# A change to a kernel

A Trainium2 kernel in raw Bass. Each change is traced through the code before it is run; then its result is given, and at the end why.

## The inputs

From the reference program:

~~~python
kernel_name = 'mk_gnn_resnorm_d4_gnn_r8_4827f5'
~~~

The reference program's inputs, by name, type and shape:

~~~text
x: float32 [1250, 768]
src: int32 [20000]
dst: int32 [20000]
edge_type_34: int32 [20000]
edge_weight1: float32 [20000, 1]
L0_gnn_W_ah: float32 [768, 768]
L0_gnn_b_ah: float32 [768]
L0_gnn_W0: float32 [768, 768]
L0_gnn_a_src0: float32 [4, 192]
L0_gnn_a_dst0: float32 [4, 192]
L0_gnn_b0: float32 [768]
L0_gnn_W1: float32 [768, 768]
L0_gnn_a_src1: float32 [4, 192]
L0_gnn_a_dst1: float32 [4, 192]
L0_gnn_b1: float32 [768]
L0_gnn_W2: float32 [768, 768]
L0_gnn_a_src2: float32 [4, 192]
L0_gnn_a_dst2: float32 [4, 192]
L0_gnn_b2: float32 [768]
L0_gnn_W_out: float32 [2304, 768]
L0_gnn_b_out: float32 [768]
L1_gnn_W: float32 [768, 768]
L1_gnn_b: float32 [768]
L2_gnn_W: float32 [64, 64]
L2_gnn_attn_l: float32 [1, 12, 64]
L2_gnn_attn_r: float32 [1, 12, 64]
L2_gnn_W_res: float32 [64, 64]
L3_gnn_W_rel: float32 [34, 768, 768]
L3_gnn_W_root: float32 [768, 768]
L3_gnn_b_rgcn: float32 [768]
L3_gnn_W_gcn: float32 [768, 768]
L3_gnn_b_gcn: float32 [768]
~~~

## The kernel

This version passes the check below. Parts that the changes do not touch are left out, as marked.

~~~python
from contextlib import ExitStack, contextmanager
import concourse.bass as bass
from concourse import mybir
F32 = mybir.dt.float32
F32R = mybir.dt.float32r
BF16 = mybir.dt.bfloat16
I32 = mybir.dt.int32
U16 = mybir.dt.uint16
ALU = mybir.AluOpType
ACT = mybir.ActivationFunctionType
AX = mybir.AxisListType.X
P = 128
N = 1250
NT = (N + P - 1) // P
NP = NT * P
D = 768
KC = D // P
HALF = D // 2
E = 20000
EP, ET = 125, 160
R = 34
RT = (E + R * (P - 1)) // P + 1
# ... lines 23 to 29 left out
EPS_LN = 1e-5
TINY = 1e-16
WORK = 5 * KC * D
WAYS = 8
class Steps:
    def __init__(self, eng, sem, carrier=None):
        self.eng, self.sem, self.base, self.k, self.carrier = eng, sem, 0, 0, carrier
    def __call__(self, ins):
        ins.then_inc(self.sem, 1)
        self.k += 1
        self.eng.wait_ge(self.sem, self.base + self.k)
    def count(self, ins):
        ins.then_inc(self.sem, 1)
        self.k += 1
    def wait(self):
        self.eng.wait_ge(self.sem, self.base + self.k)
    def carry(self):
        self.eng.sem_inc(self.carrier, 1)
    @contextmanager
    def loop(self, times, per):
        start = self.base + self.k
        with self.eng.Fori(0, times) as i:
            self.base, self.k = start + i * per, 0
            yield i
            assert self.k == per, (self.k, per)
        self.base, self.k = start + times * per, 0
def build(nc, a, out):
    ctx = ExitStack()
    with ctx:
        def sb(name, shape, dt=F32):
            return ctx.enter_context(nc.sbuf_tensor(name, shape, dt))
        def sem(name):
            return ctx.enter_context(nc.semaphore(name))
        def dram(name, shape, dt=F32):
            return nc.dram_tensor(name, shape, dt, kind="Internal").ap()
        xa_d = dram("xa_d", (NP, D))
        h_d = [dram(f"feat{l}_d", (NP, D + 4)) for l in range(3)]
        gat_d = [dram(f"gat{l}_d", (NP, D)) for l in range(3)]
# ... lines 68 to 74 stand in the diff
        relrec_d = dram("relrec_d", (P * RT, 2), I32)
        dstrec_d = dram("dstrec_d", (P * BT, REC))
        inv_d = dram("inv_d", (NP * R, 1))
        lrow_d = dram("lrow_d", (24 * NT, P))
        shift_d = dram("shift_d", (12, 3, NP), BF16)
        cnt = sb("cnt", [P, NT * NP], U16)
        ct = sb("ct", [P, NT * CW], U16)
        ident = sb("ident", [P, P])
# ... lines 83 to 89 left out
        end_rel = sb("end_rel", [1, R + 2], I32)
# ... lines 91 to 94 left out
        with nc.sbuf_tensor("mask1", [P, NT * NP], BF16) as mask1, nc.sbuf_tensor("work", [P, WORK], F32) as work, \
             nc.sbuf_tensor("hbuf", [P, NT * (D + 12)], F32) as hbuf:
            pass
        with nc.sbuf_tensor("xsplit7", [P, 8 * D], F32R) as xsplit7:
# ... lines 99 to 102 left out
        wplain = sb("wplain", [P, KC * D])
        hsplit = sb("hsplit", [P, NT * (D + 12)], F32R)
        ps = ctx.enter_context(nc.psum_tensor("ps", [P, 8, 512], F32))
# ... lines 106 to 109 left out
        mask2v = ct[:, :].bitcast(BF16).rearrange("p (j n) -> p j n", j=NT)
        drec3 = drec[:, :].rearrange("p (k c) -> p k c", c=REC)
        class Carve:
            def __init__(self, region, size):
                self.region, self.size, self.at = region, size, 0
            def __call__(self, n, dt=F32, parts=P):
                w = n if dt in (F32, I32) else (n + 1) // 2
                v = self.region[0:parts, self.at:self.at + w]
                self.at += w
                assert self.at <= self.size, self.at
                return v if dt is F32 else v.bitcast(dt)
        def tile_rows(j):
            return N - j * P if isinstance(j, int) and j == NT - 1 else P
        def halves(v):
            return v.rearrange("p (a n) -> p a n", a=2)
        met = sem("met")
        meetings = {}
        def meet(eng):
            meetings[eng] = meetings.get(eng, 0) + 1
            eng.drain().then_inc(met, 1)
            eng.wait_ge(met, 5 * meetings[eng])
        dve_step, act_step, pool_step = sem("dve_step"), sem("act_step"), sem("pool_step")
        dve_carrier, pool_carrier = sem("dve_carrier"), sem("pool_carrier")
        dense_sems = {n: sem("dense_" + n) for n in ("w_in0", "w_in1", "turned", "taken", "product", "emptied")}
# ... lines 134 to 140 stand in the diff
                self.rows, self.w, self.K = rows, weights, len(rows)
                self.w_at, self.rows_at, self.xt_at = w_at, rows_at, xt_at
                self.bias, self.bias_at = bias, bias_at
                self.pick = f"w_in{dense_counts['stages'] % 2}"
                dense_counts["stages"] += 1
                self.w_in, self.rows_in = dense_sems[self.pick], dense_sems["rows_in"]
                self.turned = dense_sems["turned"]
                self.taken = dense_sems["taken"]
                self.product = dense_sems["product"]
# ... lines 150 to 156 stand in the diff
                self.all_products = dense_counts["product"]
            def weight(self, c):
                return self.w_at[c // KC][:, c % KC, :] if isinstance(self.w_at, list) else self.w_at[:, c, :]
            def load(self, sp, parts=None):
                for r in range(self.K) if parts is None else parts:
                    sp.dma_start(self.w_at[r] if isinstance(self.w_at, list) else self.w_at[:, r * KC:(r + 1) * KC, :],
                                 self.w[r].rearrange("(c p) n -> p c n", p=P)).then_inc(self.w_in, 16)
                if self.bias is not None and (parts is None or 1 in parts):
                    sp.dma_start(self.bias_at, self.bias.rearrange("(a n) -> a n", a=1)).then_inc(self.w_in, 16)
            def load_piece(self, sp, c):
                sp.dma_start(self.w_at[:, c, :], self.w[0][c * P:(c + 1) * P, :]).then_inc(self.w_in, 16)
            def stream_tile(self, sp, j, u, rows=None):
                n = rows or tile_rows(j)
                sp.wait_ge(self.turned, self.b["turned"] + self.K * (j + 1))
                for r in range(self.K):
                    sp.dma_start(self.rows_at[0:n, u, r, :], self.rows[r][bass.ds(j * P, n), :]).then_inc(self.rows_in[u], 16)
                if self.beside is not None:
                    sp.wait_ge(self.emptied, self.b["emptied"] + j + 1)
                    sp.dma_start(self.beside[1][0:n, u, :], self.beside[0][bass.ds(j * P, n), :]).then_inc(self.beside[2][u], 16)
# ... lines 176 to 185 left out
            def multiply(self, pe):
                K = self.K
                pe.wait_ge(self.turned, self.b["turned"] + 0)
                pe.wait_ge(self.product, self.b["product"])
                pe.sem_inc(self.turned, 2 * K)
                pe.sem_inc(self.product, 2)
                pe.wait_ge(self.w_in, self.b[self.pick] + 16 * (K * self.pieces + (self.bias is not None)))
                def turn(i, u, r):
                    q = K * u + r
                    if r == 0:
                        pe.wait_ge(self.rows_in[u], self.b["rows_in"] + 16 * K * (i + 1))
                    if K > 1 and q >= 2:
                        pe.wait_ge(self.taken, self.b["taken"] + 2 * K * i + q - 1)
                    for c in range(KC):
                        last = pe.transpose(ps[:, 2 * (q % 2) + c // 3, (c % 3) * P:(c % 3 + 1) * P],
                                            self.rows_at[:, u, r, c * P:(c + 1) * P], ident[:, :])
                    last.then_inc(self.turned, 1)
                def times(i, u):
                    j = 2 * i + u
                    pe.wait_ge(self.taken, self.b["taken"] + K * (j + 1))
                    pe.wait_ge(self.emptied, self.b["emptied"] + j + 1)
# ... lines 207 to 224 left out
                    last.then_inc(self.product, 1)
                if K == 1:
# ... lines 227 to 232 left out
                    for u in range(2):
                        times(NT // 2 - 1, u)
                else:
                    with pe.Fori(0, NT // 2) as i:
                        for u in range(2):
# ... lines 238 to 243 stand in the diff
                pe.sem_inc(self.turned, 2)
                pe.sem_inc(self.product, 2)
                def turn(j):
                    pe.wait_ge(self.rows_in[j % 2], self.b["rows_in"] + 16 * (j // 2 + 1))
                    for c in range(KC):
                        last = pe.transpose(ps[:, c // 3, (c % 3) * P:(c % 3 + 1) * P], self.rows_at[:, j % 2, 0, c * P:(c + 1) * P],
                                            ident[:, :])
                    last.then_inc(self.turned, 1)
                def times(j):
                    pe.wait_ge(self.emptied, self.b["emptied"] + j + 2)
                    for h in range(2):
                        o = ps[:, 2 + h, 0:HALF]
                        for c in range(KC):
                            last = pe.matmul(o, self.xt_at[:, j % 2, c, :], self.weight(c)[:, h * HALF:(h + 1) * HALF],
                                             start=(c == 0), stop=(c == KC - 1 and self.bias is None))
                        if self.bias is not None:
                            last = pe.matmul(o, ones[0:1, :], self.bias_at[:, h * HALF:(h + 1) * HALF], start=False, stop=True)
                    last.then_inc(self.product, 1)
                turn(0)
                pe.wait_ge(self.w_in, self.b[self.pick] + 16 * (1 + (self.bias is not None)))
                for j in range(NT):
                    pe.wait_ge(self.taken, self.b["taken"] + j + 1)
# ... lines 266 to 269 left out
            def take(self, act, i, u, col=None, step=None):
                K, j = self.K, 2 * i + u
                act.wait_ge(self.product, self.b["product"] + j + 1)
                for r in range(K):
                    q = K * u + r
                    act.wait_ge(self.turned, self.b["turned"] + 2 * K + 2 * K * i + q + 1)
                    if col is None:
                        ins = act.activation(self.xt_at[:, u, r * KC:(r + 1) * KC, :].rearrange("p (a b) n -> p a (b n)", a=2),
                                             ps[:, 0:2, 0:HALF] if self.single else ps[:, 2 * (q % 2):2 * (q % 2) + 2, 0:HALF], ACT.Copy)
                    else:
                        for c in range(KC):
                            ins = act.activation(self.xt_at[:, u, r * KC + c, :],
                                                 ps[:, 2 * (q % 2) + c // 3, (c % 3) * P:(c % 3 + 1) * P],
                                                 ACT.Relu, bias=col[:, r * KC + c:r * KC + c + 1])
                    if self.split is not None and col is None:
                        ins = act.activation(halves(self.split[2][:, u, :]), ps[:, 2 * (q % 2):2 * (q % 2) + 2, 0:HALF], ACT.Copy)
                    elif self.split is not None:
                        step(ins)
                        ins = act.activation(self.split[2][:, u, :], self.xt_at[:, u].rearrange("p c n -> p (c n)"), ACT.Copy)
                    ins.then_inc(self.taken, 1)
            def split_weights(self, v, step):
                whi, wlo, _, _, (s_w, _), n = self.split
                w = self.w_at.rearrange("p c n -> p (c n)")
                v.wait_ge(self.w_in, self.b[self.pick] + 16)
# ... lines 294 to 296 left out
            def low_rows(self, v, i, u):
                _, _, xhi, xlo, (_, s_x), n = self.split
                v.wait_ge(self.taken, self.b["taken"] + 2 * i + u + 1)
                v.wait_ge(self.product, self.b["product"] + 2 * i + u + 1)
                v.tensor_tensor(xlo[:, u, :], self.xt_at[:, u].rearrange("p c n -> p (c n)"), xhi[:, u, :].bitcast(F32), ALU.subtract)\
                 .then_inc(s_x, 1)
            def take_and_empty(self, act, loop, per, empty, before=None):
                for u in range(2):
                    self.take(act, 0, u)
                with loop(NT // 2 - 1, per) as i:
                    if before is not None:
                        before(i + 1)
                    for u in range(2):
                        empty(2 * i + u, u, i)
                        self.take(act, i + 1, u)
                for u in range(2):
                    empty(NT - 2 + u, u, NT // 2 - 1)
            def psum(self, u):
                if self.single:
                    return ps[:, 2:4, 0:HALF]
                return ps[:, 4 + 2 * u:6 + 2 * u, 0:HALF]
        norm_var, norm_root = sem("norm_var"), sem("norm_root")
        class Norm:
            used = 0
            def __init__(self):
                self.var, self.root = norm_var, norm_root
                self.b = NT * Norm.used
                Norm.used += 1
            def vector(self, v, step, z, j):
                st = small[:, 0:12].rearrange("p (a n) -> p a n", a=2)
                mv = small[:, 12:14]
                step.count(v.bn_stats(st[:, 0, :], z[:, 0:HALF]))
                step(v.bn_stats(st[:, 1, :], z[:, HALF:D]))
                step.carry()
                step(v.bn_aggr(mv, st))
                v.tensor_scalar(small[:, 14:15], mv[:, 1:2], EPS_LN, None, ALU.add).then_inc(self.var, 1)
                v.wait_ge(self.root, self.b + j + 1)
                step(v.reciprocal(small[:, 16:17], small[:, 15:16]))
                step(v.tensor_scalar(z, z, mv[:, 0:1], small[:, 16:17], ALU.subtract, ALU.mult))
            def scalar(self, act, j):
                act.wait_ge(self.var, self.b + j + 1)
                act.activation(small[:, 15:16], small[:, 14:15], ACT.Sqrt).then_inc(self.root, 1)
            VSTEPS = 5
# ... lines 340 to 459 left out
        def dve_phase1(v, step):
            v.wait_ge(s_edges, 48)
            v.wait_ge(s_const, 2)
            src, dst, typ = (edges[:, k, :] for k in range(3))
# ... lines 464 to 472 left out
            for g, b0, nb, _, _, _ in PREFIX:
                key = rec[:, :, 2] if g == 0 else fbuf[:, 1, :]
# ... lines 475 to 572 left out
        def scatter(g, which):
            before = 0 if which == 1 else 16 * (ET // WAYS)
# ... lines 575 to 667 left out
        def act_phase3(act):
            def row(j, u):
                act.wait_ge(s_cturn, j + 1)
                act.wait_ge(s_rused, j + 1)
                act.activation(crow[:, u, :], ct[:, bass.ds(j * CW, NP)], ACT.Copy).then_inc(s_row, 1)
            def turned(j, u):
# ... lines 674 to 688 left out
            act.activation(dinv[:, :], deg, ACT.Sqrt).then_inc(s_root, 1)
# ... lines 690 to 695 left out
        def act_lr_rows(act, n, lrt):
            act.wait_ge(att_sems[0][0], n)
            act.activation(lrt[0:12 * NT, :], ps[0:12 * NT, 7, 0:2 * P], ACT.Copy).then_inc(att_sems[0][1], 1)
# ... lines 699 to 709 left out
        class Attention:
            H, CUTS = 12, [(0, 418), (418, 834), (834, N)]
            AHEAD = NT
            def __init__(self, C, mask, columns, outs, isolated):
                self.C, self.mask, self.columns, self.outs, self.isolated = C, mask, columns, outs, isolated
                self.narrow = C < P
                self.banks = 2 if self.narrow else 5
# ... lines 717 to 722 stand in the diff
                self.Rb.append(cv(N))
                self.p = [cv(NP) for _ in range(3)]
                self.junk = cv(N)
                self.o = [cv(NT * C) for _ in range(2)]
                if self.narrow:
# ... lines 728 to 741 left out
                H, T = self.H, NT * self.H
# ... lines 743 to 751 left out
            def sp(self, sp):
                H = self.H
# ... lines 754 to 761 left out
                def features(h):
                    if self.narrow:
                        return
                    if h >= 3:
# ... lines 766 to 771 stand in the diff
                                 allow_slow_non_contiguous=True).then_inc(self.s_c_out, 16)
                    sp.wait_ge(self.s_c_out, self.at["c_out"] + 16 * (h + 1))
                    if h >= 2:
                        sp.wait_ge(self.s_add, self.at["add"] + 3 * NT * (h - 1))
# ... lines 776 to 784 left out
                for h in range(H):
                    if h + 3 < H:
                        l_row(h + 3)
                    if h + 1 < H:
# ... lines 789 to 795 stand in the diff
                    beside(h)
                    g.wait_ge(self.s_out, self.at["out"] + h + 1)
                    dram, h0 = self.outs[h]
                    g.dma_start(dram.rearrange("(j p) n -> p j n", p=P)[:, :, h0 * C:(h0 + 1) * C],
                                self.o[h % 2].rearrange("p (j c) -> p j c", j=NT)).then_inc(self.s_stored[h % 2], 16)
                for u in range(2):
                    g.wait_ge(self.s_stored[u], self.at["stored"] + 16 * (self.H // 2))
            def dve(self, v, step):
                H, C = self.H, self.C
# ... lines 805 to 817 left out
                def shifts(h):
# ... lines 819 to 832 left out
                    v.tensor_tensor(b[2], self.d, b[1], ALU.subtract).then_inc(self.s_c, 1)
                def weigh(q):
                    p = self.p[q % 3]
                    v.wait_ge(self.s_exp, self.at["exp"] + 3 * (q + 1))
                    v.scalar_tensor_tensor(p[:, 0:N], p[:, 0:N], 1.0, cnt3[:, q % NT, 0:N], ALU.min, ALU.mult).then_inc(self.s_p, 1)
                def evict(h):
                    if self.narrow:
# ... lines 840 to 846 stand in the diff
                    o = self.o[h % 2].rearrange("p (b t c) -> p b t c", b=self.banks, c=C)
                    step(v.tensor_scalar(den, acc[:, :, :, C], TINY, None, ALU.max if self.narrow else ALU.add))
                    step(v.reciprocal(self.den, self.den))
                    for b in range(self.banks):
                        ins = v.tensor_tensor(o[:, b], acc[:, b, :, 0:C], den[:, b].unsqueeze(2).to_broadcast([P, self.tpb, C]), ALU.mult)
                        ins.then_inc(self.s_free, 1)
                    v.wait_ge(self.s_free, self.at["free"] + self.banks * (h + 1))
                    v.sem_inc(self.s_out, 1)
# ... lines 855 to 862 left out
                late = 3 if self.narrow else 0
                for q in range(NT * H):
                    weigh(q)
# ... lines 866 to 872 stand in the diff
                    if q >= NT * H:
                        return [lambda: None] * 3
                    h, s = divmod(q, NT)
# ... lines 876 to 931 left out
            def act(self, act):
                H = self.H
                def relu(q, b):
# ... lines 935 to 943 left out
                    act.activation(ps[:, b, 0:c1 - c0], self.Rb[h % 2][:, c0:c1], ACT.Relu, bias=lr[:, col:col + 1]).then_inc(self.s_relu, 1)
                def exponent(q, b):
# ... lines 946 to 950 left out
                    act.wait_ge(self.s_add, self.at["add"] + 3 * q + b + 1)
                    act.activation(self.p[q % 3][:, c0:c1], ps[:, b, 0:c1 - c0], ACT.Exp, bias=self.l2[:, col:col + 1], scale=1.0 - SLOPE)\
                       .then_inc(self.s_exp, 1)
                def sums_out(h):
# ... lines 955 to 957 left out
                    for k, n0 in enumerate(range(0, NP, 512)):
                        n1 = min(NP, n0 + 512)
                        act.activation(self.flat[:, n0:n1], ps[0:self.C + 1, 3 + k, 0:n1 - n0], ACT.Copy).then_inc(self.s_flat, 1)
# ... lines 961 to 983 left out
        def store_tiles(g, step, ready, slots, dst, stored, before=0):
            def store(j, u):
                g.wait_ge(ready, before + j + 1)
                step.carry()
                n = tile_rows(j) if dst is out else P
                g.dma_start(dst[bass.ds(j * P, n), :], slots[0:n, u, :]).then_inc(stored[u], 16)
            with g.Fori(0, NT // 2 - 1) as i:
                for u in range(2):
                    store(2 * i + u, u)
            for u in range(2):
                store(NT - 2 + u, u)
            for u in range(2):
                g.wait_ge(stored[u], 8 * before + 16 * (NT // 2))
        def two(name):
            return [sem(f"{name}{u}") for u in range(2)]
# ... lines 999 to 1010 left out
        for l in range(3):
            whi4, wlo4 = (wsplit[:, (2 * (l % 2) + k) * KC * D:(2 * (l % 2) + k + 1) * KC * D] for k in range(2))
            W_OUT.append(Dense(f"wout{l}", [gat_d[l]], [a["L0_gnn_W_out"][l * D:(l + 1) * D, :]],
                               wplain[:, :].rearrange("p (c n) -> p c n", c=KC), rows4, xt4,
                               split=(whi4, wlo4, xhi4, xlo4, (s_split4, s_low4), l), pieces=KC))
# ... lines 1016 to 1047 left out
        def dve_wout(v, step):
            def split(l, c):
# ... lines 1050 to 1090 left out
        class Convolution:
            def __init__(self, turn, rows, weight, bias, x_dram, out_dram):
# ... lines 1093 to 1096 left out
                self.dense = Dense("conv", [rows], [weight], work[:, 3 * KC * D:4 * KC * D].rearrange("p (c n) -> p c n", c=KC),
                                   xp(2 * D).rearrange("p (u r n) -> p u r n", u=2, r=1),
                                   xp(2 * D).rearrange("p (u c n) -> p u c n", u=2, c=KC),
                                   split=(whi, wlo, xhi, xlo, (conv_sems["w_split"], conv_sems["x_low"]), turn))
# ... lines 1101 to 1122 left out
            def act(self, act, step):
                d = self.dense
                def empty(j, u, i):
                    act.wait_ge(d.product, d.b["product"] + j + 3)
                    act.activation(halves(self.g[:, bass.ds(j * D, D)]), d.psum(u), ACT.Copy, scale=dinv[:, bass.ds(j, 1)])\
                       .then_inc(self.s_ghi, 1)
# ... lines 1129 to 1202 left out
            def pool(self, g, step):
                store_tiles(g, step, self.s_ready, self.z, self.out_dram, self.stored, self.at)
# ... lines 1205 to 1221 left out
        def sp_heads(sp):
            for vec, name in zip(avecs5, ("L2_gnn_attn_l", "L2_gnn_attn_r")):
                sp.dma_start(vec, a[name].rearrange("o h c -> (o h c)").partition_broadcast(P)).then_inc(s_vecs, 16)
# ... lines 1225 to 1228 left out
            with sp.Fori(0, NT // 2) as i:
                for u in range(2):
                    j = 2 * i + u
                    sp.wait_ge(s_turn5, j + 1)
                    sp.dma_start(rows5[:, u, :], x2_d[bass.ds(j * P, P), :]).then_inc(s_rows5[u], 16)
# ... lines 1234 to 1260 left out
        def act_heads(act, step):
# ... lines 1262 to 1264 left out
            with step.loop(NT // 2, 4) as i:
# ... lines 1266 to 1271 left out
                for u in range(2):
                    j = 2 * i + u
                    act.wait_ge(s_res5[u], 16 * (i + 1))
                    for hf in range(2):
                        act.wait_ge(s_prod5, 2 * j + hf + 3)
                        for b, n in ((0, 2), (1, 1)):
                            blocks = ps[:, 4 + 2 * hf + b, 0:n * 2 * P].rearrange("p (c k m) -> p c k m", k=2, m=P)
                            head = 6 * hf + 4 * b
                            act.activation(hbuf[:, bass.ds(j * (D + 12) + head * 65, 65 * 2 * n)].rearrange("p (c h m) -> p c h m", h=2, m=65)[:, :, :, 0:64],
                                           blocks[:, :, 0, :].rearrange("p c (h m) -> p c h m", h=2), ACT.Copy)
                            ins = act.activation(res5[:, u, head * 64:head * 64 + n * P].rearrange("p (c m) -> p c m", m=P),
                                                 blocks[:, :, 1, :], ACT.Copy)
                        step(ins)
                        act.sem_inc(s_free5, 1)
# ... lines 1286 to 1364 stand in the diff
                    g.wait_ge(s_turn7, k - GW + 1)
                g.indirect_dma_start(out=rows7[:, k % GW, 0, :], out_offset=None, in_=x3_d,
                                     in_offset=bass.IndirectOffsetOnAxis(relrec[:, 2 * k:2 * k + 1], 0)).then_inc(s_gath[k % GW], 16)
            def low(k):
# ... lines 1369 to 1375 stand in the diff
                if k + GW < RT:
                    gather(k + GW)
                low(k)
# ... lines 1379 to 1386 stand in the diff
                if not isinstance(k, int) or k >= 2:
                    pe.wait_ge(s_take7, k - 1)
                for c in range(KC):
                    last = pe.transpose(ps[:, 2 * (u % 2) + c // 3, (c % 3) * P:(c % 3 + 1) * P], rows7[:, u % GW, 0, c * P:(c + 1) * P], ident[:, :])
                last.then_inc(s_turn7, 1)
            def messages(k, u):
                r = pe.value_load(tile_rel[0:1, bass.ds(k, 1)], min_val=0, max_val=R - 1)
                pe.wait_ge(s_split7, r + 2)
# ... lines 1395 to 1397 left out
                for h in range(2):
                    for q, (x, w) in enumerate(((xhi7, whi7), (xhi7, wlo7), (xlo7, whi7))):
                        for c in range(KC):
                            last = pe.matmul(ps[:, 4 + 2 * (u % 2) + h, 0:HALF], x[:, u, c * P:(c + 1) * P],
                                             w[:, bass.ds(base + (c * D + h * HALF), HALF)],
                                             start=(q == 0 and c == 0), stop=(q == 2 and c == KC - 1))
# ... lines 1404 to 1409 stand in the diff
                    turn(u + 2, i + 1 + (u + 2) // GW, GW * i + u + 2)
                    messages(GW * i + u, u)
            for k in range(whole * GW, RT):
                if k + 2 < RT:
# ... lines 1414 to 1429 stand in the diff
                    act.wait_ge(s_lo7, k - 1)
                if not isinstance(k, int) or k >= XW:
                    act.wait_ge(s_prod7, k - 1)
                step.count(act.activation(xt7[:, u % 2].rearrange("p (a b) n -> p a (b n)", a=2),
                                          ps[:, 2 * (u % 2):2 * (u % 2) + 2, 0:HALF], ACT.Copy))
                step(act.activation(halves(xhi7[:, u % XW, :]), ps[:, 2 * (u % 2):2 * (u % 2) + 2, 0:HALF], ACT.Copy))
                act.sem_inc(s_take7, 1)
            def store(k, u, stores):
                act.wait_ge(s_prod7, k + 3)
# ... lines 1439 to 1442 left out
                act.dma_start(msg_d[bass.ds(k * P, P), :], msg7[:, u % 2, :]).then_inc(s_msgst[u % 2], 16)
# ... lines 1444 to 1462 left out
            for u in range(2):
                act.wait_ge(s_msgst[u], 16 * (RT // 2 + 1))
# ... lines 1465 to 1500 left out
        def dve_sum(v, step):
            v.tensor_copy(rows8, drec3[:, :, 3]).then_inc(s_idx8, 1)
            def select(k, u):
                if not isinstance(k, int) or k >= 2:
                    v.wait_ge(s_sum8, k - 1)
                v.tensor_tensor(sel8[:, GT * u:GT * (u + 1), :], iota[:, 0:P].unsqueeze(1).to_broadcast([P, GT, P]),
                                drec3[:, bass.ds(GT * k, GT), 1].unsqueeze(2).to_broadcast([P, GT, P]), ALU.is_equal).then_inc(s_sel8, 1)
            def add(k, u):
# ... lines 1509 to 1526 left out
        def sp_h1(sp):
            sp.dma_start(h1_d.rearrange("(j p) n -> p j n", p=P), hbuf[:, 0:NT * D].rearrange("p (j n) -> p j n", j=NT)).then_inc(s_h1, 16)
# ... lines 1529 to 1531 left out
        def _(sp):
# ... lines 1533 to 1535 left out
            sp.dma_start(inv_d.rearrange("(j p r) c -> p j (r c)", p=P, r=R), inv).then_inc(s_invd, 16)
# ... lines 1537 to 1542 left out
            sp_wout(sp)
            meet(sp)
            conv1.sp(sp)
            meet(sp)
# ... lines 1547 to 1555 stand in the diff
            meet(sp)
            sp_h1(sp)
            meet(sp)
            conv3.sp(sp)
            meet(sp)
        @block.tensor
        def _(pe):
# ... lines 1563 to 1569 left out
            meet(pe)
            conv1.pe(pe)
            meet(pe)
            pe_heads(pe)
# ... lines 1574 to 1580 stand in the diff
            meet(pe)
            meet(pe)
            conv3.pe(pe)
            meet(pe)
        @block.scalar
        def _(act):
# ... lines 1587 to 1594 left out
            conv1.act(act, step)
            meet(act)
            act_heads(act, step)
# ... lines 1598 to 1604 stand in the diff
            meet(act)
            conv3.act(act, step)
            meet(act)
        @block.vector
        def _(v):
# ... lines 1610 to 1617 left out
            conv1.dve(v, step)
            meet(v)
            self_loops(v, step, ALU.subtract)
# ... lines 1621 to 1631 stand in the diff
            meet(v)
            conv3.dve(v, step)
            meet(v)
        @block.gpsimd
        def _(g):
# ... lines 1637 to 1640 left out
            g.wait_ge(s_invs, 16 * RT)
            meet(g)
            pool_wout(g, step)
            meet(g)
            conv1.pool(g, step)
# ... lines 1646 to 1654 stand in the diff
            meet(g)
            meet(g)
            conv3.pool(g, step)
# ... lines 1658 to 1678 left out
~~~

## The check

Each version is built for the chip and then run in the instruction-level simulator with its race detector on. The run must end, and the outputs must be finite and agree with the reference within bounds. A version can fail by a data race, a semaphore race, a deadlock, NaN or inf, wrong values, a read of memory that it has not written, or a refusal by the build. The simulator fills memory that was never written with NaN and refuses most reads of bytes that still belong to an earlier tile.

## Change 1, to the kernel above

~~~diff
--- before.py
+++ after.py
@@ -68,7 +68,6 @@
         x1_d = dram("x1_d", (NP, D))
         x2_d = dram("x2_d", (NP, D))
         res_d = dram("res_d", (NP, D))
-        agg2_d = dram("agg2_d", (NP, D))
         x3_d = dram("x3_d", (NP, D))
         h1_d = dram("h1_d", (NP, D))
         msg_d = dram("msg_d", (RT * P, D))
@@ -134,7 +133,7 @@
         dense_sems["rows_in"] = [sem(f"dense_rows_in{u}") for u in range(2)]
         dense_counts = {n: 0 for n in [*dense_sems, "stages"]}
         class Dense:
-            def __init__(self, name, rows, weights, w_at, rows_at, xt_at, bias=None, bias_at=None, beside=None, split=None, single=False, pieces=1):
+            def __init__(self, name, rows, weights, w_at, rows_at, xt_at, bias=None, bias_at=None, beside=None, split=None, single=False, pieces=1, resident=False):
                 self.split = split
                 self.single, self.pieces = single, pieces
                 self.beside = beside
@@ -150,7 +149,7 @@
                 self.emptied = dense_sems["emptied"]
                 K, nw = self.K, 16 * (self.K * pieces + (bias is not None))
                 self.b = dict(dense_counts)
-                for key, more in ((self.pick, nw), ("rows_in", 16 * K * (NT // 2)), ("turned", K * (NT + 2)), ("taken", K * NT),
+                for key, more in ((self.pick, nw), ("rows_in", 0 if resident else 16 * K * (NT // 2)), ("turned", K * (NT + 2)), ("taken", K * NT),
                                   ("product", NT + 2), ("emptied", NT + 2)):
                     dense_counts[key] += more
                 self.all_turned = dense_counts["turned"]
@@ -238,6 +237,32 @@
                             for r in range(K):
                                 turn(i, u, r)
                             times(i, u)
+            def multiply_resident(self, pe, rows, ready):
+                pe.wait_ge(self.turned, self.b["turned"] + 0)
+                pe.wait_ge(self.product, self.b["product"])
+                pe.sem_inc(self.turned, 2)
+                pe.sem_inc(self.product, 2)
+                pe.wait_ge(self.w_in, self.b[self.pick] + 16)
+                def turn(j):
+                    pe.wait_ge(ready, j + 1)
+                    if j >= 2:
+                        pe.wait_ge(self.taken, self.b["taken"] + j - 1)
+                    for c in range(KC):
+                        last = pe.transpose(ps[:, 2 * (j % 2) + c // 3, (c % 3) * P:(c % 3 + 1) * P], rows(j)[:, c * P:(c + 1) * P], ident[:, :])
+                    last.then_inc(self.turned, 1)
+                def times(j):
+                    pe.wait_ge(self.taken, self.b["taken"] + j + 1)
+                    pe.wait_ge(self.emptied, self.b["emptied"] + j + 1)
+                    for h in range(2):
+                        for c in range(KC):
+                            last = pe.matmul(ps[:, 4 + 2 * (j % 2) + h, 0:HALF], self.xt_at[:, j % 2, c, :],
+                                             self.weight(c)[:, h * HALF:(h + 1) * HALF], start=(c == 0), stop=(c == KC - 1))
+                    last.then_inc(self.product, 1)
+                turn(0)
+                for j in range(NT):
+                    if j + 1 < NT:
+                        turn(j + 1)
+                    times(j)
             def multiply_single(self, pe, between):
                 pe.wait_ge(self.turned, self.b["turned"] + 0)
                 pe.wait_ge(self.product, self.b["product"])
@@ -717,6 +742,8 @@
                 self.b0 = 6 if self.narrow else 3
                 self.tpb = NT // self.banks
                 cv = Carve(work, WORK)
+                if self.narrow:
+                    cv(NT * D)
                 self.Lb = [cv(N) for _ in range(2)]
                 self.Rb = [cv(N)]
                 self.lrt = cv(2 * P)
@@ -766,6 +793,13 @@
                         sp.wait_ge(self.s_agg, self.at["agg"] + NT * (h - 2))
                     sp.dma_start(self.slots[h % 3], h_d[h // 4].rearrange("(j p) n -> p j n", p=P)[:, :, (h % 4) * 193:(h % 4 + 1) * 193])\
                       .then_inc(self.s_feat[h % 3], 16)
+                def parts(h):
+                    if not self.narrow:
+                        return
+                    if h:
+                        sp.wait_ge(s_cols6, h)
+                    for k, dram in enumerate((res_d, x2_d)):
+                        sp.dma_start(parts6[:, k], dram.rearrange("(j p) n -> p j n", p=P)[:, :, h * 64:(h + 1) * 64]).then_inc(s_parts6, 16)
                 def shift(h):
                     sp.wait_ge(self.s_c, self.at["c"] + h + 1)
                     sp.dma_start(shift_d[h].rearrange("t (j p) -> p t j", p=P), self.parts[h % 2].rearrange("p (t j) -> p t j", t=3),
@@ -789,7 +823,20 @@
                         r_row(h + 1)
                     if h + 2 < H:
                         features(h + 2)
+                    parts(h)
+                    if h + 2 < H:
                         shift(h + 2)
+            def pool_rows(self, g, step):
+                for h in range(self.H - 1):
+                    g.wait_ge(self.s_out, self.at["out"] + h + 1)
+                    self.columns_of_rows(g, step, h)
+            def columns_of_rows(self, eng, step, h):
+                o = self.o[h % 2].rearrange("p (j c) -> p j c", j=NT)
+                eng.wait_ge(s_parts6, 32 * (h + 1))
+                step(eng.tensor_tensor(o, o, parts6[:, 0], ALU.add))
+                step(eng.tensor_scalar(o, o, 0.0, None, ALU.max))
+                step(eng.tensor_tensor(z6[:, :, h * 64:(h + 1) * 64], o, parts6[:, 1], ALU.add))
+                eng.sem_inc(s_cols6, 1)
             def pool(self, g, beside=lambda h: None):
                 C = self.C
                 for h in range(self.H):
@@ -840,7 +887,9 @@
                         v.wait_ge(self.s_back, h + 1)
                     else:
                         v.wait_ge(self.s_agg, self.at["agg"] + NT * (h + 1))
-                    if h >= 2:
+                    if h >= 2 and self.narrow:
+                        v.wait_ge(s_cols6, h - 1)
+                    elif h >= 2:
                         v.wait_ge(self.s_stored[h % 2], self.at["stored"] + 16 * (h // 2))
                     acc = ps[:, self.b0:self.b0 + self.banks, 0:self.tpb * (C + 1)].rearrange("p b (t c) -> p b t c", c=C + 1)
                     den = self.den.rearrange("p (b t) -> p b t", b=self.banks)
@@ -866,7 +915,13 @@
                     maximum(q + NT + self.AHEAD)
                     if q >= NT and q % NT == late:
                         evict(q // NT - 1)
+                    if self.narrow and q >= 2 * NT and q % (2 * NT) == late + 4:
+                        stats6(v, step, q // NT - 1)
                 evict(H - 1)
+                if self.narrow:
+                    v.wait_ge(s_cols6, H - 1)
+                    self.columns_of_rows(v, step, H - 1)
+                    stats6(v, step, H - 1)
             def pe(self, pe):
                 H, C = self.H, self.C
                 def add(q):
@@ -1286,79 +1341,106 @@
                     act.dma_start(res_d[bass.ds(j * P, P), :], res5[:, u, :]).then_inc(s_res5[u], 16)
             for u in range(2):
                 act.wait_ge(s_res5[u], 16 * (NT // 2 + 1))
-        att2 = Attention(D // 12, mask2v, [(h * NT, (12 + h) * NT) for h in range(12)], [(agg2_d, h) for h in range(12)], True)
+        z6 = work[:, 0:NT * D].rearrange("p (j n) -> p j n", j=NT)
+        m6 = Carve(mask1[:, :].bitcast(F32), NT * NP // 2)
+        parts6 = m6(2 * NT * 64).rearrange("p (k j c) -> p k j c", k=2, j=NT)
+        w6 = m6(KC * D).rearrange("p (c n) -> p c n", c=KC)
+        st6 = m6(NT * 36).rearrange("p (j n) -> p j n", j=NT)
+        mv6 = m6(NT * 2).rearrange("p (j n) -> p j n", j=NT)
+        root6 = m6(NT)
+        s_parts6, s_cols6 = sem("x3_parts_in"), sem("x3_columns_added")
+        norm6 = Norm()
+        def stats6(v, step, h):
+            if h % 2 == 0:
+                return
+            v.wait_ge(s_cols6, h + 1)
+            for j in range(NT):
+                step.count(v.bn_stats(st6[:, j, 3 * (h - 1):3 * (h + 1)], z6[:, j, 64 * (h - 1):64 * (h + 1)]))
+        att2 = Attention(D // 12, mask2v, [(h * NT, (12 + h) * NT) for h in range(12)], None, True)
         def self_loops(v, step, op):
             for j in range(NT):
                 blk = cnt3[:, j, j * P:(j + 1) * P]
                 step.count(v.tensor_tensor(blk, blk, ident[:, :], op))
             step.wait()
-        c6 = Carve(work, WORK)
-        in6 = [c6(2 * D).rearrange("p (u n) -> p u n", u=2) for _ in range(3)]
-        s_in6, s_st6 = two("x3_parts_in"), two("x3_stored")
-        s_ready6 = sem("x3_ready")
-        norm6 = Norm()
-        def sp_join(sp):
-            W_ROOT.load(sp)
-            def parts(j, u, i):
-                if not isinstance(i, int) or i:
-                    sp.wait_ge(s_st6[u], 16 * i)
-                for t, src in zip(in6, (agg2_d, res_d, x2_d)):
-                    sp.dma_start(t[:, u, :], src[bass.ds(j * P, P), :]).then_inc(s_in6[u], 16)
+        s_st6 = two("x3_stored")
+        s_ready6, s_bias6 = sem("x3_ready"), sem("root_bias_in")
+        brow6 = work[:, 3 * KC * D:3 * KC * D + D]
+        def dve_root(v, step):
+            step.wait()
+            step.carry()
+            for j in range(NT):
+                step.count(v.bn_aggr(mv6[:, j, :], st6[:, j, :]))
+            step.wait()
+            step(v.tensor_scalar(root6, mv6[:, :, 1], EPS_LN, None, ALU.add))
+            v.sem_inc(norm6.var, NT)
+            v.wait_ge(norm6.root, norm6.b + NT)
+            step(v.reciprocal(root6, root6))
+            for j in range(NT):
+                z = z6[:, j, :]
+                v.tensor_scalar(z, z, mv6[:, j, 0:1], root6[:, j:j + 1], ALU.subtract, ALU.mult).then_inc(s_ready6, 1)
+            v.wait_ge(s_bias6, 16)
+            for j in range(NT):
+                v.wait_ge(W_ROOT.product, W_ROOT.b["product"] + j + 3)
+                v.tensor_tensor(halves(hbuf[:, j * D:(j + 1) * D]), W_ROOT.psum(j % 2), halves(brow6), ALU.add).then_inc(W_ROOT.emptied, 1)
+                c = j - 4
+                if c == 0:
+                    v.wait_ge(s_wrel, 16)
+                if c >= 0:
+                    v.wait_ge(s_st6[c % 2], 16 * (c // 2 + 1))
+                    split7(v, step, 0, c)
+        def act_root(act):
+            act.wait_ge(norm6.var, norm6.b + NT)
+            act.activation(root6, root6, ACT.Sqrt).then_inc(norm6.root, 1)
+            act.sem_inc(norm6.root, NT - 1)
+            for j in range(NT):
+                W_ROOT.take(act, j // 2, j % 2)
+        def pool_root(g, step):
+            for j in range(NT):
+                g.wait_ge(s_ready6, j + 1)
+                step.carry()
+                g.dma_start(x3_d[j * P:(j + 1) * P, :], z6[:, j, :]).then_inc(s_st6[j % 2], 16)
             for u in range(2):
-                parts(u, u, 0)
-            with sp.Fori(0, NT // 2 - 1) as i:
-                for u in range(2):
-                    parts(2 * (i + 1) + u, u, i + 1)
-                    W_ROOT.stream_tile(sp, 2 * i + u, u, P)
-            for u in range(2):
-                sp.wait_ge(s_st6[u], 16 * (NT // 2))
-                W_ROOT.stream_tile(sp, NT - 2 + u, u, P)
-        def dve_join(v, step):
-            with step.loop(NT // 2, 2 * (2 + Norm.VSTEPS)) as i:
-                for u in range(2):
-                    z = in6[0][:, u, :]
-                    v.wait_ge(s_in6[u], 48 * (i + 1))
-                    step(v.tensor_tensor(z, z, in6[1][:, u, :], ALU.add))
-                    step(v.scalar_tensor_tensor(z, z, 0.0, in6[2][:, u, :], ALU.max, ALU.add))
-                    norm6.vector(v, step, z, 2 * i + u)
-                    v.sem_inc(s_ready6, 1)
+                g.wait_ge(s_st6[u], 16 * (NT // 2))
         whi7, wlo7 = wsplit[:, 0:2 * KC * D], wsplit[:, 2 * KC * D:4 * KC * D]
         GW = XW = 4
         c7 = Carve(ct[:, :].bitcast(F32), NT * CW // 2)
         rows7 = c7(GW * D).rearrange("p (u r n) -> p u r n", u=GW, r=1)
         xt7 = c7(2 * D).rearrange("p (u c n) -> p u c n", u=2, c=KC)
         msg7 = c7(2 * D).rearrange("p (u n) -> p u n", u=2)
-        brow7 = msg7[0:1, 0, :]
         xhi7, xlo7 = (xsplit7[:, k * XW * D:(k + 1) * XW * D].rearrange("p (u n) -> p u n", u=XW) for k in range(2))
-        W_ROOT = Dense("root", [x3_d], [a["L3_gnn_W_root"]], wplain[:, :].rearrange("p (c n) -> p c n", c=KC),
-                       rows7, xt7, a["L3_gnn_b_rgcn"], brow7)
+        W_ROOT = Dense("root", [x3_d], [a["L3_gnn_W_root"]], w6, None, xt7, resident=True)
         conv3 = Convolution(1, h1_d, a["L3_gnn_W_gcn"], a["L3_gnn_b_gcn"], x3_d, out)
         s_wrel, s_msgst = sem("wrel_in"), two("messages_stored")
         s_gath = [sem(f"rows_gathered{u}") for u in range(GW)]
         s_turn7, s_take7, s_prod7, s_emp7, s_lo7 = (sem(n) for n in ("turned7", "taken7", "product7", "emptied7", "low_parts7"))
         s_split7 = sem("weights_split7")
-        s_rootout = sem("root_out")
         def sp_rel(sp):
-            sp.wait_ge(W_ROOT.product, W_ROOT.all_products)
-            with sp.Fori(0, R) as r:
-                sp.wait_ge(s_split7, r + 1)
-                sp.dma_start(wplain[:, :].rearrange("p (c n) -> p c n", c=KC),
-                             a["L3_gnn_W_rel"].rearrange("r (c p) n -> r p c n", p=P)[bass.ds(r, 1)].rearrange("r p c n -> (r p) c n"))\
-                  .then_inc(s_wrel, 16)
+            rel = a["L3_gnn_W_rel"].rearrange("r (c p) n -> r p c n", p=P)
+            w = wplain[:, :].rearrange("p (c n) -> p c n", c=KC)
+            sp.wait_ge(s_ready6, 1)
+            sp.dma_start(brow6, a["L3_gnn_b_rgcn"].partition_broadcast(P)).then_inc(s_bias6, 16)
+            sp.dma_start(w, rel[0]).then_inc(s_wrel, 16)
+            with sp.Fori(0, R - 1) as i:
+                sp.wait_ge(s_split7, i + 2)
+                sp.dma_start(w, rel[bass.ds(i + 1, 1)].rearrange("r p c n -> (r p) c n")).then_inc(s_wrel, 16)
+        def split7(v, step, u, c):
+            at = u * KC * D + c * D
+            w = wplain[:, c * D:(c + 1) * D]
+            step(v.tensor_copy(whi7[:, at:at + D], w))
+            step(v.tensor_tensor(wlo7[:, at:at + D], w, whi7[:, at:at + D].bitcast(F32), ALU.subtract))
+            if c == KC - 1:
+                v.sem_inc(s_split7, 1)
         def dve_rel(v, step):
-            v.sem_inc(s_split7, 1)
-            with step.loop(R // 2, 2 * KC) as i:
-                for u in range(2):
-                    r = 2 * i + u
-                    last = v.value_load(end_rel[0:1, bass.ds(r, 1)], min_val=0, max_val=RT)
-                    v.wait_ge(s_wrel, 16 * (r + 1))
-                    v.wait_ge(s_prod7, last + 2)
-                    for c in range(KC):
-                        at = u * KC * D + c * D
-                        w = wplain[:, c * D:(c + 1) * D]
-                        step(v.tensor_copy(whi7[:, at:at + D], w))
-                        ins = v.tensor_tensor(wlo7[:, at:at + D], w, whi7[:, at:at + D].bitcast(F32), ALU.subtract)
-                    ins.then_inc(s_split7, 1)
+            def relation(r, u):
+                last = v.value_load(end_rel[0:1, bass.ds(r, 1)], min_val=0, max_val=RT)
+                v.wait_ge(s_wrel, 16 * (r + 1))
+                v.wait_ge(s_prod7, last + 2)
+                for c in range(KC):
+                    split7(v, step, u, c)
+            with step.loop(R // 2 - 1, 4 * KC) as i:
+                for u in range(2):
+                    relation(2 * i + 1 + u, 1 - u)
+            relation(R - 1, 1)
         def pool_rel(g, step):
             def gather(k):
                 if k >= GW:
@@ -1369,7 +1451,6 @@
                 g.wait_ge(s_take7, k + 1)
                 g.tensor_tensor(xlo7[:, k % XW, :], xt7[:, k % 2].rearrange("p c n -> p (c n)"), xhi7[:, k % XW, :].bitcast(F32),
                                 ALU.subtract).then_inc(s_lo7, 1)
-            g.wait_ge(W_ROOT.turned, W_ROOT.all_turned)
             for k in range(GW):
                 gather(k)
             for k in range(RT):
@@ -1379,8 +1460,7 @@
             for u in range(GW):
                 g.wait_ge(s_gath[u], 16 * len(range(u, RT, GW)))
         def pe_rel(pe):
-            W_ROOT.multiply(pe)
-            pe.wait_ge(s_rootout, 1)
+            W_ROOT.multiply_resident(pe, lambda j: z6[:, j, :], s_ready6)
             pe.sem_inc(s_prod7, 2)
             def turn(u, gathers, k):
                 pe.wait_ge(s_gath[u % GW], 16 * gathers)
@@ -1404,6 +1484,7 @@
                 last.then_inc(s_prod7, 1)
             for k in range(2):
                 turn(k, 1, k)
+            pe.wait_ge(W_ROOT.emptied, W_ROOT.b["emptied"] + NT + 2)
             whole = (RT - 2) // GW
             with pe.Fori(0, whole) as i:
                 for u in range(GW):
@@ -1414,16 +1495,8 @@
                     turn(k + 2, (k + 2) // GW + 1, k + 2)
                 messages(k, k % GW)
         def act_rel(act, step):
-            def norms(i):
-                for u in range(2):
-                    norm6.scalar(act, 2 * i + u)
-            def empty(j, u, i):
-                act.wait_ge(W_ROOT.product, W_ROOT.b["product"] + j + 3)
-                step(act.activation(halves(hbuf[:, bass.ds(j * D, D)]), W_ROOT.psum(u), ACT.Copy))
-                act.sem_inc(W_ROOT.emptied, 1)
-            norms(0)
-            W_ROOT.take_and_empty(act, step.loop, 2, empty, before=norms)
-            act.sem_inc(s_rootout, 1)
+            act_root(act)
+            act.wait_ge(W_ROOT.product, W_ROOT.all_products)
             def take(k, u):
                 act.wait_ge(s_turn7, k + 1)
                 if not isinstance(k, int) or k >= 2:
@@ -1547,9 +1620,8 @@
             sp_heads(sp)
             meet(sp)
             sp_lr_rows(sp, 2, att2.lrt)
+            W_ROOT.load(sp)
             att2.sp(sp)
-            meet(sp)
-            sp_join(sp)
             sp_rel(sp)
             meet(sp)
             conv3.dense.load(sp)
@@ -1574,7 +1646,6 @@
             meet(pe)
             pe_lr_rows(pe, 2)
             att2.pe(pe)
-            meet(pe)
             pe_rel(pe)
             meet(pe)
             pe_sum(pe)
@@ -1598,7 +1669,6 @@
             meet(act)
             act_lr_rows(act, 2, att2.lrt)
             att2.act(act)
-            meet(act)
             act_rel(act, step)
             meet(act)
             meet(act)
@@ -1621,11 +1691,11 @@
             dve_heads(v, step)
             meet(v)
             att2.dve(v, step)
-            meet(v)
+            v.sem_inc(W_ROOT.emptied, 2)
+            v.sem_inc(s_split7, 1)
+            dve_root(v, step)
+            dve_rel(v, step)
             self_loops(v, step, ALU.add)
-            v.sem_inc(W_ROOT.emptied, 2)
-            dve_join(v, step)
-            dve_rel(v, step)
             meet(v)
             dve_sum(v, step)
             meet(v)
@@ -1646,9 +1716,8 @@
             meet(g)
             pool_heads(g, step)
             meet(g)
-            att2.pool(g)
-            meet(g)
-            store_tiles(g, step, s_ready6, in6[0], x3_d, s_st6)
+            att2.pool_rows(g, step)
+            pool_root(g, step)
             pool_rel(g, step)
             meet(g)
             pool_sum(g, step)
~~~

### Trace

1. Hunks in order.
 - `agg2_d` goes.
 - Dense gains `resident`, which adds 0 to `rows_in`.
 - `multiply_resident` is new (banks 0-3 turn, 4-7 product).
 - The narrow Carve skips NT*D words for `z6`.
 - SP gains `parts(h)` on `s_parts6`.
 - `pool_rows` and `columns_of_rows` are new, on `s_cols6`.
 - `evict` waits `s_cols6`; `stats6` joins the DVE loop.
 - `m6` is carved from mask1.
 - `dve_root`, `act_root` and `pool_root` replace the join (`s_ready6`, `s_bias6`, `s_st6`).
 - `split7` and `sp_rel` shift relation 0 forward.
 - PE waits `emptied` before messages.
 - One meeting is removed on all five engines.

2. Space. `m6` takes 1280 + 4608 + 360 + 20 + 10 = 6278 words of 6400. `w6` is words 1280..5888 and `st6` 5888..6248. If `xsplit7` (6144 words) takes mask1's freed address, does it overwrite live data? ACT writes `xhi7` only after `act.wait_ge(W_ROOT.product, W_ROOT.all_products)`, so `w6` is spent. `st6` was consumed before the `s_ready6` increments. `mv6` and `root6` start at 6248, past 6144. The overlap is harmless.

3. `work`. `z6` is 0..7680, and the attention carve starts above it with a size assert. `brow6` starts at word 13824, over old attention scratch. SP loads it after `sp.wait_ge(s_ready6, 1)`, which follows the last evict and therefore the last use of the probabilities. Part of the Carve is left out, so its total cannot be formed.

4. Could `parts` block SP into a cycle? Trip h=0 issues l_row(3), r_row(1), parts(0), shift(2). Trip 1 issues l_row(4), r_row(2), then parts(1) waits `s_cols6` >= 1. That needs evict(0), at q=13. By q=13 DVE has asked for maxima up to index 33, head 3, whose row was requested in trip 0. Head 2 work at q=20 needs shift(2), issued in trip 0. parts(2) waits on evict(1) at q=23, where maxima reach 43, head 4, requested in trip 1. Head 3 at q=30 has shift(3) after parts(1). The lag is constant to the last trip, so the printed lines show no cycle.

5. Column counts. Pool handles h=0..10, giving `s_cols6` = 11. parts(11) waits 11, and DVE waits 11, then 32*12 on `s_parts6`, then increments to 12. stats6(1) runs at q=27 after evict(1) at q=23; stats6(9) runs at q=107; stats6(11) runs at the end. Statistics slices are 0:6 through 30:36, each over 128 columns, six full groups. Evict(2) reuses `o[0]` after `s_cols6` >= 1. Only 32 more are added to `s_parts6` once the preceding column is done, so that wait is unambiguous.

6. Norm. `v.sem_inc(norm6.var, NT)` follows a completed step. ACT posts 1 from the Sqrt and 9 from `sem_inc`; DVE waits b+10, so the early sequencer increment alone cannot release it. Reciprocal is stepped before use as a pointer scalar, which answers the Trainium skill's VectorE warning about a same-engine read-after-write.

7. Root product. Turned is b+2, then +10; product is the same; emptied is 2 from DVE plus 10. take(j=0) waits product b+1 and turned b+3. At j=2 PE waits taken b+1, so banks 0-1 are free. times(2) waits emptied b+3, which is DVE's read of banks 4-5. At j=9 it waits emptied b+10, the eighth read. Messages wait b+12. `turn(0)` of the messages follows times(9), which waited taken b+10. No bank meets two engines. The operands (one PSUM input on VectorE, none on GpSimd) are legal.

8. Relations. Initial `s_split7` is 1, and relation 0 makes 2. The loop of 16 covers r=1..32 with slots 1,0, and r=33 uses slot 1. Each trip has 24 steps = 4*KC. SP loads i+1 after `s_split7` >= i+2, so `wplain` is not overwritten early. `ct` is rewritten by ACT and the gathers after attention finishes. This closes.

9. Stores. `pool_root` runs
 `g.wait_ge(s_ready6, j + 1)` and then the DMA with `.then_inc(s_st6[j % 2], 16)`.
 For j=0,2,4,6,8 all five go to `s_st6[0]`. Does anything make store 2 wait for store 0? `s_ready6` is incremented by ten consecutive DVE operations, none of which waits for a store. All five can be in flight.
 DVE meanwhile executes `v.wait_ge(s_st6[c % 2], 16 * (c // 2 + 1))`: 16 at c=0, 32 at c=2, 48 at c=4. Every one is below the final 80. The DMA page of the Trainium skill says two in-flight DMAs sharing one semaphore can fill a lower threshold together, since each engine posts its own +1. So >= 16 can be met by ten increments of store 0 and six of store 2.

10. Is that excluded by time or data? DVE reaches c=0 after product 4, which depends on `z6` readiness, not on stores; no edge orders the increments of store 2 after the wait for 16. The same holds for `s_st6[1]`. In the removed join, reuse of the slot made store j+2 follow store j's wait. The split reads `wplain` and writes `wsplit`, not the stored bytes, so no value depends on it. Pool's closing waits for 80 are full totals and protect the gathers. The fault would therefore show only as a semaphore race.

11. Other edges. `conv3.dense.load` still follows a meeting, and its `rows_in` base matches the absent streaming. `self_loops` add still precedes the meeting before conv3. Each engine loses exactly one `meet`. How `dve_wout` waits for its several weight pieces is left out, so it gives no precedent.

12. Values, bounds and deadlock close on the printed lines. The remaining defect is the partial-total wait on `s_st6[0]` and `s_st6[1]`, which several unordered DMA completions can meet. The forecast is a semaphore race reported at the first split in `dve_root`; the doubt is whether the detector treats stores on one Pool queue as ordered.

Verdict before the run: it fails with a semaphore race (chance of passing: 45 in 100).

### Result

The version failed with a semaphore race.

~~~text
SemaphoreRace: DVE (I-17473) waits for semaphore $217 x3_stored0 >= 16, which can be met by Pool (I-20347) (incremented it to 16) and also by Pool (I-20371) (incremented it to 80): on hardware the wait may pass after either.
~~~

## Trying a fix

Steps 9 and 10 found this fault: DVE's wait for `x3_stored0` >= 16 is the c=0 wait on `s_st6[0]`, and Pool's five unchained even stores reach 16 to 80. In `pool_root`, each store must wait for its predecessor on that semaphore; this keeps the split's pacing and mends `s_st6[1]`.

~~~diff
--- before.py
+++ after.py
@@ -1398,4 +1398,6 @@
             for j in range(NT):
                 g.wait_ge(s_ready6, j + 1)
+                if j >= 2:
+                    g.wait_ge(s_st6[j % 2], 16 * (j // 2))
                 step.carry()
                 g.dma_start(x3_d[j * P:(j + 1) * P, :], z6[:, j, :]).then_inc(s_st6[j % 2], 16)
~~~

Store j+2 is now issued only after store j's full 16, so its increments are ordered after those that DVE's waits for 16, 32 and 48 count. Pool waits only on its own earlier stores, so no cycle arises, and the closing totals stay 80. The added waits touch no buffer or count elsewhere. What remains is a second fault hidden behind this message, likely in parts that are left out, such as the address taken by `xsplit7`. Chance of passing: 84 in 100.

The patched version failed with a data race.

~~~text
RaceCondition: Single-core race (core 0)
WRITE(wsplit) without proper synchronization with prior op READ(work) that updates x3_stored0 to 64, but this WRITE only waited on x3_stored0 >= 48. The prior op is SDMA packets on SWDGE queue 0 (qPoolDynamic) engines 0,1,2,3,4,5,6,7,8,9,10,11,12,13,14,15 (#552 on engine 0).
Prior Instruction I-20370 :  PL DMACopy out=[dt.float32@x3_d_set+589824:[[768, 128], [1, 768]]] in=[dt.float32@work_set+4608:[[23040, 128], [1, 768]]] queue=qPoolDynamic mode=Copy oob_is_err=True cce_op=AluOpType.bypass single_packet=False ant_dge_precooked=False  update:S[x3_stored0]+=16
Current Instruction I-17543 : DVE TensorCopy wait:S[product7]>=R[DVE_tmp_17540] out=[dt.float32r@wsplit_set+4608:[[18432, 128], [1, 768]]] in=[dt.float32@wplain_set:[[4608, 128], [1, 768]]]  update:S[dve_step]++1
~~~

### A second try, on top of the first

The semaphore race is gone, and a fault that it hid now shows. Pool's I-20370 reads `work_set+4608`, which is `z6` row 6 (6 * 768), and adds the increment that takes `x3_stored0` to 64. DVE's I-17543 is `split7` for relation 1: slot 1, c=0 writes `whi7` from word 4608 of `wsplit`. The detector finds that these bytes meet, so `wsplit` likely reuses the address of `work`, and step 10's claim that no value depends on the stores is wrong. Relation 0 in slot 0 covers rows 0 to 5, and its waits stop at 48 on each semaphore, stores 0 to 5. Slot 1 covers words 4608 to 9216, hence rows 6 to 9. DVE needs both totals of 80 before `dve_rel`; the end of `dve_root` is the latest place that leaves relation 0 untouched.

~~~diff
--- before.py
+++ after.py
@@ -1389,4 +1389,6 @@
                     v.wait_ge(s_st6[c % 2], 16 * (c // 2 + 1))
                     split7(v, step, 0, c)
+            for u in range(2):
+                v.wait_ge(s_st6[u], 16 * (NT // 2))
         def act_root(act):
             act.wait_ge(norm6.var, norm6.b + NT)
~~~

Five stores of 16 on each semaphore make 80, so every read of `z6` by a store ends before slot 1 is written. PE's reads of these rows ended with the products for which DVE already waited. The stores need nothing from DVE after `s_ready6`, so the waits cannot close a cycle, and full totals are unambiguous. The risk is one more overlap between `work`, `wsplit` and `xsplit7` that the left-out allocations conceal. Chance of passing: 85 in 100.

The patched version passed the check.

The pass shows that the check finds no race left; the patched version was not run on a chip. The patches cure both faults, at the price of overlap between stores on one semaphore. No run tested the second hunk alone. The address of `wsplit` is a guess at left-out lines that the race report supports. "the latest place that leaves relation 0 untouched" is false: `relation` could wait later, just before `split7`.

## Why change 1 failed

The Trainium skill's DMA page gives the first rule: with several DMAs in flight on one semaphore, increments of a later one can fill a partial count. Before the change, `sp.wait_ge(s_st6[u], 16 * i)` held back each refill, so the next store on that semaphore followed it.

The second fault comes under another rule: a write over bytes that a DMA reads must be ordered after that read, as a wait for the DMA's full completion count orders it, and tensors of different names can share bytes. The addresses of `mask1`, `work` and `hbuf` are released for reuse, and the data race of the second run is a write of `wsplit` against a read of `work`. The waits beside `split7` were therefore needed for data, on a chip too.

In the passing kernel SP streamed the last rows only after `sp.wait_ge(s_st6[u], 16 * (NT // 2))`, and loaded the relation weights only after all root products. So every split came after every store. The resident rows and the early load removed that chain.

The trace in hindsight. Step 9 decided the first fault, and step 10 rightly found no edge between the later stores and the wait. Its claim that the split does not write the stored bytes, so that no value depends on the wait, is refuted by the second run. It compares names, while the placement of `wsplit` is left out and step 2 had already met a tensor placed on a freed address. Step 8, which closes the relations, and step 12, which lets the values close on the printed lines, share that gap. The forecast of the semaphore race does not rest on it.

The first result settles the doubt in step 12: stores on the one Pool queue do not count as ordered completions for this wait. That the patched version passed supports the closures in steps 2 to 7 and 11 as far as the simulator goes. Step 4 rests partly on left-out lines of the row loads and of `maximum`; step 3 leaves the carve total open, since part of the carve is left out.

To carry over. When a change replaces a slot-reusing store loop by stores from a resident buffer, check what now keeps the next DMA on each semaphore behind the last one's completion, or behind the wait that counts the last one; if nothing does either, only a wait for the full total is sound. Check also, by address and not by name, which later writes reuse the buffer's bytes, and hold each of them behind the stores that read those bytes.
